# A change to a kernel

A Trainium2 kernel in raw Bass. Each change is traced through the code before it is run; then its result is given, and at the end why.

## The inputs

From the reference program:

~~~python
kernel_name = 'mk_dlrm_tower_d1_rec_r8_b3b4ac'
~~~

The reference program's inputs, by name, type and shape:

~~~text
dense_ctx: float32 [512, 16]
ids: int32 [512, 40]
tbl_0: float32 [1000, 32]
tbl_1: float32 [125000, 32]
tbl_2: float32 [1250, 32]
tbl_3: float32 [1000, 32]
tbl_4: float32 [12500, 32]
tbl_5: float32 [1000, 32]
tbl_6: float32 [125000, 32]
tbl_7: float32 [12500, 32]
tbl_8: float32 [1250, 32]
tbl_9: float32 [125000, 32]
tbl_10: float32 [1250, 32]
tbl_11: float32 [1250, 32]
tbl_12: float32 [1250, 32]
tbl_13: float32 [1000, 32]
tbl_14: float32 [1000, 32]
tbl_15: float32 [12500, 32]
tbl_16: float32 [1250, 32]
tbl_17: float32 [1250, 32]
tbl_18: float32 [1250, 32]
tbl_19: float32 [1250, 32]
tbl_20: float32 [1250, 32]
tbl_21: float32 [12500, 32]
tbl_22: float32 [1250, 32]
tbl_23: float32 [12500, 32]
tbl_24: float32 [1250, 32]
tbl_25: float32 [1000, 32]
tbl_26: float32 [1250, 32]
tbl_27: float32 [1000, 32]
tbl_28: float32 [12500, 32]
tbl_29: float32 [1250, 32]
tbl_30: float32 [125000, 32]
tbl_31: float32 [125000, 32]
tbl_32: float32 [12500, 32]
tbl_33: float32 [1250, 32]
tbl_34: float32 [1250, 32]
tbl_35: float32 [1000, 32]
tbl_36: float32 [1250, 32]
tbl_37: float32 [1000, 32]
tbl_38: float32 [12500, 32]
tbl_39: float32 [1250, 32]
W_top1: float32 [32, 512]
b_top1: float32 [512]
W_top2: float32 [512, 256]
b_top2: float32 [256]
W_top3: float32 [256, 1]
L0_rec_W: float32 [780, 32, 32]
L0_rec_dense_w: float32 [780, 16]
L0_rec_dense_b: float32 [16]
L0_rec_gamma: float32 [16]
L0_rec_beta: float32 [16]
~~~

## The kernel

This version passes the check below.

~~~python
import numpy as np
import concourse.bass as bass
from concourse import mybir
from contextlib import ExitStack
B, F, E, D = 512, 40, 32, 16
CTX = 16
N1, N2 = 512, 256
LN_EPS = 0.001
P = 128
BT = B // P
R = P // E
G = F // R
ROWS_OF = [sum(range(1, j + 1)) for j in range(G)]
NBR = G * (G + 1) // 2
HALVES = 2
BH = B // HALVES
TH = BH // P
CR = 4
NC = -(-NBR // CR)
RAW = 4
PRODS = 3
LAG = 2
RING = 6
XT = 4
HIGH_BITS = 0xFFFFF000
def build(nc, ids, tables, w_nat, w_dense, dense_b, gamma, beta, ctx_in, w1, b1, w2, b2, w3,
          ident_in, sel_in, out):
    fp32, f32r, i32, u32 = mybir.dt.float32, mybir.dt.float32r, mybir.dt.int32, mybir.dt.uint32
    ALU, ACT, AX = mybir.AluOpType, mybir.ActivationFunctionType, mybir.AxisListType
    with ExitStack() as ctx:
        def sb(name, shape, dt=fp32):
            return ctx.enter_context(nc.sbuf_tensor(name, shape, dt))
        def pb(name, shape, dt=fp32):
            return ctx.enter_context(nc.psum_tensor(name, shape, dt))
        def sem(name):
            return ctx.enter_context(nc.semaphore(name))
        w_stack = sb("w_stack", [P, R, NBR, P], f32r)
        x_stack = sb("x_stack", [P, G, R, BH], f32r)
        xT = sb("xT", [P, XT, BH])
        emb = sb("emb", [P, RING, TH, R, E])
        emb_high = sb("emb_high", [P, TH, R, E])
        emb_parts = sb("emb_parts", [P, TH, R, 2, E], f32r)
        wd_sb = sb("wd_sb", [P, NBR * R, D])
        prod = sb("prod", [P, PRODS, R, BH])
        ids_sb = sb("ids_sb", [P, F, BT], i32)
        ident_r = sb("ident_r", [P, P], f32r)
        spread = sb("spread", [P, 4 * R + 2, E], f32r)
        ident_raw = emb_high[:].rearrange("p t r e -> p (t r e)")[:, 0:P]
        ident = ident_r[:].bitcast(fp32)
        early = sb("early", [P, (RAW + 2) * CR * P])
        w_raw = early[:, 0:RAW * CR * P].rearrange("p (u c) -> p u c", u=RAW)
        w_high = early[:, RAW * CR * P:].rearrange("p (u c) -> p u c", u=2)
        w_parts = x_stack[:, G - 2:G].rearrange("p j q b -> p (j q b)").rearrange("p (s u c) -> p s u c", s=2, u=2)
        w_high_r, w_low_r = w_parts[:, 0], w_parts[:, 1]
        w2_sb = early[:, 0:N1 // P * N2].rearrange("p (k n) -> p k n", n=N2)
        a1 = early[:, N1 // P * N2:N1 // P * (N2 + BH)].rearrange("p (k b) -> p k b", b=BH)
        a2 = early[:, N1 // P * (N2 + BH):N1 // P * (N2 + BH) + N2 // P * BH].rearrange("p (k b) -> p k b", b=BH)
        hT = early[:, 5 * CR * P:5 * CR * P + BH]
        catT = early[0:D + CTX, 5 * CR * P + BH:5 * CR * P + 2 * BH]
        y_sb = early[2 * E:2 * E + 1, 5 * CR * P + BH:5 * CR * P + 2 * BH]
        w1_sb = sb("w1_sb", [D + CTX, N1])
        sel = sb("sel", [P, D])
        db_sb = sb("db_sb", [P, 1])
        gcol = sb("gcol", [D + CTX, 1])
        bcol = sb("bcol", [D + CTX, 1])
        b1_sb = sb("b1_sb", [P, N1 // P])
        b2_sb = sb("b2_sb", [P, N2 // P])
        w3_sb = sb("w3_sb", [P, N2 // P])
        h_sb = sb("h_sb", [P, TH, D])
        sq = sb("sq", [P, TH, D])
        var = sb("var", [P, TH])
        std = sb("std", [P, TH])
        rstd = sb("rstd", [P, TH])
        eps = sb("eps", [P, 1])
        cat = sb("cat", [P, BT, D + CTX])
        t_ps = [pb(f"t_ps{i}", [P, R, BH]) for i in range(2)]
        hT_ps = pb("hT_ps", [P, HALVES, BH])
        x_ps = [pb(f"x_ps{i}", [P, 2, BH]) for i in range(2)]
        top_ps = pb("top_ps", [P, BH])
        ids_in = sem("ids_in")
        gathered = [sem(f"gathered{g}") for g in range(HALVES * G)]
        w_in = [sem(f"w_in{i}") for i in range(RAW)]
        w_high_ready = sem("w_high_ready")
        w_split = sem("w_split")
        w_high_kept = sem("w_high_kept")
        w_spread = sem("w_spread")
        w_kept = {e: sem(f"w_kept_{e}") for e in ("act", "dve")}
        ident_kept = sem("ident_kept")
        ident_in_sb = sem("ident_in_sb")
        consts_in = sem("consts_in")
        top_in = sem("top_in")
        memset_done = sem("memset_done")
        high_ready = sem("high_ready")
        x_split = sem("x_split")
        high_kept = sem("high_kept")
        filled = sem("filled")
        kept = sem("kept")
        t_ready = sem("t_ready")
        prod_ready = sem("prod_ready")
        summed = sem("summed")
        h_copied = sem("h_copied")
        centred_ready = sem("centred_ready")
        ln = sem("ln")
        var_ready = sem("var_ready")
        std_ready = sem("std_ready")
        cat_ready = sem("cat_ready")
        cat_turned = sem("cat_turned")
        catT_ready = sem("catT_ready")
        l1_ready = sem("l1_ready")
        a1_ready = sem("a1_ready")
        l2_ready = sem("l2_ready")
        a2_ready = sem("a2_ready")
        y_ready = sem("y_ready")
        y_kept = sem("y_kept")
        stored = sem("stored")
        block = ctx.enter_context(nc.Block())
        NG = HALVES * G
        NS = HALVES * NBR
        FILLS = 2
        ORDER = [(half, J, I) for half in range(HALVES) for J in range(G) for I in range(J + 1)]
        FIRST = [ORDER.index((g // G, g % G, 0)) for g in range(NG)]
        LAST = [ORDER.index((g // G, g % G, g % G)) for g in range(NG)]
        HALF_END = [LAST[G - 1], LAST[NG - 1]]
        AHEAD = 3
        SPLIT_AT, FILL_AT = {}, {}
        for g in range(AHEAD, NG):
            lead = min(5, g % G - 3) if g >= G + 3 else 5
            SPLIT_AT[g] = max(FIRST[g] - lead, FILL_AT[g - 1][1] if g > AHEAD else 0)
            FILL_AT[g] = [min(SPLIT_AT[g] + 1 + k, FIRST[g]) for k in range(FILLS)]
        def split_after_chunk(c):
            return [g for g in range(AHEAD) if c == 4 * (g + 1)]
        def fill_after_chunk(c):
            return [g for g in range(AHEAD) if c == min(4 * (g + 1) + 1, NC - 1)]
        def split_before(s):
            return [g for g in range(AHEAD, NG) if s == SPLIT_AT[g]]
        def fill_before(s, k):
            return [g for g in range(AHEAD, NG) if s == FILL_AT[g][k]]
        KEPT = 5
        def chunk_rows(c):
            return min(CR, NBR - c * CR)
        def copier(c, q):
            return "act" if q < 2 or (q == 2 and c % 2 == 0) else "dve"
        def copied(engine, c, q):
            return sum(copier(*x) == engine for x in ((d, p) for d in range(c + 1) for p in range(R)) if x <= (c, q))
        def w_bank(q):
            return t_ps[q // 2][:, 2 * (q % 2):2 * (q % 2) + 2, :].rearrange("p a b -> p (a b)")
        def keep_spread(c, engine, copy):
            for q in range(R):
                if copier(c, q) == engine:
                    cols = chunk_rows(c) * P
                    copy(w_stack[:, q, c * CR:c * CR + chunk_rows(c), :].rearrange("p k c -> p (k c)"),
                         w_bank(q)[:, 0:cols], R * c + q + 1)
        CONSTS = 16 * R
        TOP = 16 * 10
        def blocks(I, J):
            return R if I < J else R - 1
        LN = 3
        L1, L2 = N1 // P, N2 // P
        PIECES = ([("sums",), ("center",), ("variance",), ("scale",), ("turn",)] + [("layer1", c) for c in range(L1)] +
                  [("layer2", c, k) for c in range(L2) for k in range(L1)] + [("layer3",)])
        TOP_FROM = 1
        def pieces_after(s):
            n = s - HALF_END[0] - LAG - TOP_FROM
            return [PIECES[0]] if s == HALF_END[0] + LAG else [PIECES[n]] if 0 < n < len(PIECES) else []
        def layer_bank(half, layer, c):
            if half < HALVES - 1:
                return top_ps[:]
            return t_ps[c // 2][:, 2 * (c % 2), :] if layer == 1 else x_ps[c][:, 0, :]
        @block.sync
        def _(sp):
            sp.dma_start(ids_sb[:], ids).then_inc(ids_in, 16)
            sp.dma_start(ident_raw, ident_in).then_inc(ident_in_sb, 16)
            for c in range(NC):
                if c >= RAW:
                    sp.wait_ge(w_split, c - RAW + 1)
                sp.dma_start(w_raw[:, c % RAW, 0:chunk_rows(c) * P],
                             w_nat[:, c * CR * P:(c * CR + chunk_rows(c)) * P]).then_inc(w_in[c % RAW], 16)
            for j in range(R):
                sp.dma_start(wd_sb[j * E:(j + 1) * E].rearrange("p k d -> p (k d)"),
                             w_dense[j:j + 1, :].to_broadcast([E, NBR * R * D])).then_inc(consts_in, 16)
            sp.wait_ge(memset_done, 1)
            sp.wait_ge(w_split, NC)
            for dst, src in ((sel[:], sel_in), (db_sb[0:D], dense_b), (gcol[0:D], gamma),
                             (bcol[0:D], beta), (w1_sb[:], w1), (b1_sb[:], b1),
                             (w2_sb, w2.rearrange("(k p) n -> p k n", p=P)), (b2_sb[:], b2),
                             (w3_sb[:], w3),
                             (cat[:, :, D:], ctx_in.rearrange("(t p) c -> p t c", p=P))):
                sp.dma_start(dst, src).then_inc(top_in, 16)
            for half in range(HALVES):
                sp.wait_ge(y_kept, half + 1)
                sp.dma_start(out[:, half * BH:(half + 1) * BH], y_sb).then_inc(stored, 16)
            sp.wait_ge(stored, 16 * HALVES)
        @block.gpsimd
        def _(pool):
            pool.wait_ge(ids_in, 16)
            for g in range(NG):
                half, J = divmod(g, G)
                if g >= RING:
                    pool.wait_ge(x_split, g - RING + 1)
                    pool.wait_ge(filled, FILLS * (g - RING + 1))
                for t in range(TH):
                    for r in range(R):
                        f = J * R + r
                        pool.indirect_dma_start(
                            emb[:, g % RING, t, r, :], None, tables[f],
                            bass.IndirectOffsetOnAxis(ap=ids_sb[:, f, half * TH + t:half * TH + t + 1], axis=0),
                        ).then_inc(gathered[g], 16)
        @block.scalar
        def _(act):
            def keep_high(g):
                act.wait_ge(high_ready, g + 1)
                if g >= 1:
                    act.wait_ge(filled, FILLS * g)
                act.activation(emb_parts[:, :, :, 0, :], emb_high[:], ACT.Copy).then_inc(high_kept, 1)
            def keep_parts(g):
                act.wait_ge(filled, FILLS * g + 1)
                for u in range(2):
                    for place in range(2):
                        act.activation(x_stack[place * 2 * E:(place + 1) * 2 * E, g % G, u::2, :],
                                       x_ps[0][u * 2 * E:(u + 1) * 2 * E], ACT.Copy).then_inc(kept, 1)
            def keep_xT(g):
                act.wait_ge(filled, FILLS * g + 2)
                if g >= XT:
                    act.wait_ge(prod_ready, LAST[g - XT] + 1)
                act.activation(xT[:, g % XT, :], x_ps[1][:, 0, :], ACT.Copy).then_inc(kept, 1)
            def top(half, piece, c=0, k=0):
                if piece == "variance":
                    act.wait_ge(var_ready, half + 1)
                    act.activation(std[:], var[:], ACT.Sqrt, bias=eps[:], scale=1.0 / D).then_inc(std_ready, 1)
                if piece == "turn":
                    act.wait_ge(cat_turned, half + 1)
                    if half == 0:
                        act.wait_ge(top_in, TOP)
                    act.activation(catT, top_ps[0:D + CTX, :], ACT.Identity, bias=bcol[:],
                                   scale=gcol[:]).then_inc(catT_ready, 1)
                if piece == "layer1":
                    act.wait_ge(l1_ready, L1 * half + c + 1)
                    act.activation(a1[:, c, :], layer_bank(half, 1, c), ACT.Relu, bias=b1_sb[:, c:c + 1]).then_inc(a1_ready, 1)
                if piece == "layer2" and k == L1 - 1:
                    act.wait_ge(l2_ready, L2 * half + c + 1)
                    act.activation(a2[:, c, :], layer_bank(half, 2, c), ACT.Relu, bias=b2_sb[:, c:c + 1]).then_inc(a2_ready, 1)
                if piece == "layer3":
                    act.wait_ge(y_ready, half + 1)
                    if half == 1:
                        act.wait_ge(stored, 16)
                    act.activation(y_sb, top_ps[0:1, :], ACT.Copy).then_inc(y_kept, 1)
            act.wait_ge(memset_done, 1)
            act.activation(std[:, 0:1], eps[:], ACT.Sqrt)
            act.wait_ge(ident_in_sb, 16)
            act.activation(ident_r[:], ident_raw, ACT.Copy).then_inc(ident_kept, 1)
            for q in range(R):
                rows = slice(q * E, (q + 1) * E)
                act.activation(spread[rows, 4 * q + 2:4 * q + 4, :], ident_raw[rows, rows].unsqueeze(1).to_broadcast([E, 2, E]),
                               ACT.Copy).then_inc(ident_kept, 1)
            def keep_w_high(c):
                act.wait_ge(w_high_ready, c + 1)
                if c >= 2:
                    act.wait_ge(w_spread, R * (c - 1))
                cols = slice(0, chunk_rows(c) * P)
                act.activation(w_high_r[:, c % 2, cols], w_high[:, c % 2, cols], ACT.Copy).then_inc(w_high_kept, 1)
            def copy_w(dst, src, spread_count):
                act.wait_ge(w_spread, spread_count)
                act.activation(dst, src, ACT.Copy).then_inc(w_kept["act"], 1)
            keep_w_high(0)
            for c in range(NC):
                if c + 1 < NC:
                    keep_w_high(c + 1)
                keep_spread(c, "act", copy_w)
                for g in fill_after_chunk(c):
                    keep_parts(g)
                    keep_xT(g)
                for g in split_after_chunk(c):
                    keep_high(g)
            for s in range(NS):
                for g in split_before(s):
                    keep_high(g)
                for g in fill_before(s, 0):
                    keep_parts(g)
                for g in fill_before(s, 1):
                    keep_xT(g)
                for piece in pieces_after(s):
                    top(0, *piece)
            for piece in PIECES:
                top(1, *piece)
        @block.vector
        def _(dve):
            def split_chunk(c):
                cols = slice(0, chunk_rows(c) * P)
                dve.wait_ge(w_in[c % RAW], 16 * (c // RAW + 1))
                if c >= 2:
                    dve.wait_ge(w_high_kept, c - 1)
                    dve.wait_ge(w_split, c - 1)
                dve.tensor_scalar(w_high[:, c % 2, cols].bitcast(u32), w_raw[:, c % RAW, cols].bitcast(u32),
                                  HIGH_BITS, None, ALU.bitwise_and).then_inc(w_high_ready, 1)
                dve.wait_ge(w_high_ready, c + 1)
                if c >= 2:
                    dve.wait_ge(w_spread, R * (c - 1))
                dve.tensor_tensor(w_low_r[:, c % 2, cols], w_raw[:, c % RAW, cols], w_high[:, c % 2, cols],
                                  ALU.subtract).then_inc(w_split, 1)
            def copy_w(dst, src, spread_count):
                dve.wait_ge(w_spread, spread_count)
                dve.tensor_copy(dst, src).then_inc(w_kept["dve"], 1)
            def split_group(g):
                dve.wait_ge(gathered[g], 16 * R * TH)
                if g >= 1:
                    dve.wait_ge(high_kept, g)
                    dve.wait_ge(x_split, g)
                if g >= 1:
                    dve.wait_ge(filled, FILLS * g)
                x = emb[:, g % RING].rearrange("p t r e -> p (t r) e")
                high = emb_high[:].rearrange("p t r e -> p (t r) e")
                parts = emb_parts[:].rearrange("p t r s e -> p (t r) s e")
                dve.tensor_scalar(high.bitcast(u32), x.bitcast(u32), HIGH_BITS, None,
                                  ALU.bitwise_and).then_inc(high_ready, 1)
                dve.wait_ge(high_ready, g + 1)
                dve.tensor_tensor(parts[:, :, 1, :], x, high, ALU.subtract).then_inc(x_split, 1)
            def top(half, piece, c=0, k=0):
                if piece == "sums":
                    dve.wait_ge(summed, HALF_END[half] + 1)
                    if half == 0:
                        dve.wait_ge(top_in, TOP)
                    dve.tensor_scalar(hT, hT_ps[:, half, :], db_sb[:], None, ALU.add).then_inc(h_copied, 1)
                if piece == "variance":
                    centred = top_ps[:, 0:TH * D].rearrange("p (t d) -> p t d", d=D)
                    dve.wait_ge(centred_ready, half + 1)
                    dve.tensor_copy(h_sb[:], centred).then_inc(ln, 1)
                    dve.wait_ge(ln, LN * half + 1)
                    dve.tensor_tensor(sq[:], h_sb[:], h_sb[:], ALU.mult).then_inc(ln, 1)
                    dve.wait_ge(ln, LN * half + 2)
                    dve.tensor_reduce(var[:], sq[:], AX.X, ALU.add).then_inc(var_ready, 1)
                if piece == "scale":
                    dve.wait_ge(std_ready, half + 1)
                    dve.reciprocal(rstd[:], std[:]).then_inc(ln, 1)
                    dve.wait_ge(ln, LN * half + LN)
                    dve.tensor_tensor(cat[:, half * TH:(half + 1) * TH, 0:D], h_sb[:],
                                      rstd[:].unsqueeze(2).to_broadcast([P, TH, D]), ALU.mult).then_inc(cat_ready, 1)
            dve.memset(spread[:].bitcast(fp32), 0.0)
            dve.memset(hT_ps[:], 0.0)
            dve.memset(db_sb[:], 0.0)
            dve.memset(gcol[:], 1.0)
            dve.memset(bcol[:], 0.0)
            dve.memset(eps[:], LN_EPS).then_inc(memset_done, 1)
            split_chunk(0)
            for c in range(NC):
                if c + 1 < NC:
                    split_chunk(c + 1)
                keep_spread(c, "dve", copy_w)
                for g in split_after_chunk(c):
                    split_group(g)
            for s, (half, J, I) in enumerate(ORDER):
                g = half * G + J
                for ahead in split_before(s):
                    split_group(ahead)
                dve.wait_ge(t_ready, s + 1)
                if I == 0:
                    dve.wait_ge(kept, KEPT * (g + 1))
                if s >= PRODS:
                    dve.wait_ge(summed, s - PRODS + 1)
                n = blocks(I, J)
                dve.tensor_tensor(prod[:, s % PRODS, 0:n, :], t_ps[s % 2][:, 0:n, :],
                                  xT[:, g % XT:g % XT + 1, :].to_broadcast([P, n, BH]), ALU.mult).then_inc(prod_ready, 1)
                for piece in pieces_after(s):
                    top(0, *piece)
            for piece in PIECES:
                top(1, *piece)
        @block.tensor
        def _(pe):
            def fill(g, k):
                if g >= 1:
                    pe.wait_ge(kept, KEPT * g - (1 - k))
                if k == 0:
                    pe.wait_ge(x_split, g + 1)
                    pe.wait_ge(high_kept, g + 1)
                for t in range(TH):
                    cols = slice(t * P, (t + 1) * P)
                    if k == 0:
                        for r in range(0, R, 2):
                            last = pe.matmul(x_ps[0][:, r // 2, cols],
                                             emb_parts[:, t, r:r + 2].rearrange("p r s e -> p (r s e)"),
                                             ident_r[:], start=True, stop=True)
                    else:
                        last = pe.transpose(x_ps[1][:, 0, cols],
                                            emb[:, g % RING, t].rearrange("p r e -> p (r e)"), ident)
                last.then_inc(filled, 1)
            def sum_step(s):
                half, J, I = ORDER[s]
                row = ROWS_OF[J] + I
                pe.wait_ge(prod_ready, s + 1)
                if s == HALF_END[0] + 1:
                    pe.wait_ge(h_copied, 1)
                for q in range(blocks(I, J)):
                    last = pe.matmul(hT_ps[q * E:q * E + D, half, :], wd_sb[:, row * R + q, :], prod[:, s % PRODS, q, :],
                                     start=row == (0 if q < R - 1 else 1), stop=row == (NBR - 1 if q < R - 1 else NBR - 2))
                last.then_inc(summed, 1)
            def top(half, piece, c=0, k=0):
                if piece == "center":
                    pe.wait_ge(h_copied, half + 1)
                    for t in range(TH):
                        last = pe.matmul(top_ps[:, t * D:(t + 1) * D], hT[:, t * P:(t + 1) * P], sel[:], start=True,
                                         stop=True)
                    last.then_inc(centred_ready, 1)
                if piece == "turn":
                    pe.wait_ge(cat_ready, half + 1)
                    for t in range(TH):
                        last = pe.transpose(top_ps[0:D + CTX, t * P:(t + 1) * P], cat[:, half * TH + t, :], ident)
                    last.then_inc(cat_turned, 1)
                if piece == "layer1":
                    if c == 0:
                        pe.wait_ge(catT_ready, half + 1)
                    elif half == 0:
                        pe.wait_ge(a1_ready, c)
                    pe.matmul(layer_bank(half, 1, c), w1_sb[:, c * P:(c + 1) * P], catT, start=True,
                              stop=True).then_inc(l1_ready, 1)
                if piece == "layer2":
                    if c == 0:
                        pe.wait_ge(a1_ready, L1 if half == 0 else L1 * half + k + 1)
                    elif k == 0 and half == 0:
                        pe.wait_ge(a2_ready, c)
                    last = pe.matmul(layer_bank(half, 2, c), w2_sb[:, k, c * P:(c + 1) * P], a1[:, k, :],
                                     start=k == 0, stop=k == L1 - 1)
                    if k == L1 - 1:
                        last.then_inc(l2_ready, 1)
                if piece == "layer3":
                    for k in range(L2):
                        pe.wait_ge(a2_ready, L2 * half + k + 1 if half else L2)
                        last = pe.matmul(top_ps[0:1, :], w3_sb[:, k:k + 1], a2[:, k, :], start=k == 0,
                                         stop=k == L2 - 1)
                    last.then_inc(y_ready, 1)
            pe.wait_ge(ident_kept, 1 + R)
            for c in range(NC):
                cols = slice(0, chunk_rows(c) * P)
                pe.wait_ge(w_high_kept, c + 1)
                pe.wait_ge(w_split, c + 1)
                for q in range(R):
                    if c >= 1:
                        e = copier(c - 1, q)
                        pe.wait_ge(w_kept[e], copied(e, c - 1, q))
                    pe.matmul(w_bank(q)[:, cols], spread[:, 4 * q + 2:4 * q + 6, :].rearrange("p s e -> p (s e)"),
                              w_high_r[:, c % 2, cols], start=True, stop=False)
                    pe.matmul(w_bank(q)[:, cols], spread[:, 4 * q:4 * q + 4, :].rearrange("p s e -> p (s e)"),
                              w_low_r[:, c % 2, cols], start=False, stop=True).then_inc(w_spread, 1)
                for g in fill_after_chunk(c):
                    for k in range(FILLS):
                        fill(g, k)
            for e in w_kept:
                pe.wait_ge(w_kept[e], copied(e, NC - 1, R - 1))
            for s, (half, J, I) in enumerate(ORDER):
                for k in range(FILLS):
                    for g in fill_before(s, k):
                        fill(g, k)
                row = ROWS_OF[J] + I
                if I == 0:
                    pe.wait_ge(kept, KEPT * (half * G + J + 1) - 1)
                if s >= 2:
                    pe.wait_ge(prod_ready, s - 1)
                for q in range(blocks(I, J)):
                    last = pe.matmul(t_ps[s % 2][:, q, :], w_stack[:, q, row, :], x_stack[:, I, q, :],
                                     start=True, stop=True)
                last.then_inc(t_ready, 1)
                if s == LAG:
                    pe.wait_ge(consts_in, CONSTS)
                if s >= LAG:
                    sum_step(s - LAG)
                for piece in pieces_after(s):
                    top(0, *piece)
            for s in range(NS - LAG, NS):
                sum_step(s)
            for piece in PIECES:
                top(1, *piece)
def kernel(**inputs):
    import concourse.bacc as bacc
    from concourse.bass_utils import run_bass_kernel_spmd
    a = {k: np.ascontiguousarray(v) for k, v in inputs.items()}
    arrays = {}
    arrays["ids"] = np.ascontiguousarray(a["ids"].reshape(BT, P, F).transpose(1, 2, 0).astype(np.int32, copy=False))
    for f in range(F):
        arrays[f"tbl_{f}"] = a[f"tbl_{f}"]
    pair = np.full((F, F), -1)
    pair[np.triu_indices(F, 1)] = np.arange(F * (F - 1) // 2)
    w_nat = np.zeros((R, E, NBR, R, E), a["L0_rec_W"].dtype)
    w_dense = np.zeros((R, NBR, R, D), a["L0_rec_dense_w"].dtype)
    for J in range(G):
        for I in range(J + 1):
            for q in range(R):
                for r in range(R):
                    p = pair[I * R + q, J * R + r]
                    if p >= 0:
                        w_nat[q, :, ROWS_OF[J] + I, r, :] = a["L0_rec_W"][p]
                        w_dense[r, ROWS_OF[J] + I, q, :] = a["L0_rec_dense_w"][p]
    arrays["w_nat"] = w_nat.reshape(P, NBR * P)
    arrays["w_dense"] = w_dense.reshape(R, NBR * R * D)
    arrays["dense_b"] = a["L0_rec_dense_b"].reshape(D, 1)
    arrays["gamma"] = a["L0_rec_gamma"].reshape(D, 1)
    arrays["beta"] = a["L0_rec_beta"].reshape(D, 1)
    arrays["ctx_in"] = a["dense_ctx"]
    arrays["w1"] = a["W_top1"]
    arrays["b1"] = np.ascontiguousarray(a["b_top1"].reshape(N1 // P, P).T)
    arrays["w2"] = a["W_top2"]
    arrays["b2"] = np.ascontiguousarray(a["b_top2"].reshape(N2 // P, P).T)
    arrays["w3"] = np.ascontiguousarray(a["W_top3"].reshape(N2 // P, P).T)
    arrays["ident_in"] = np.eye(P, dtype=np.float32)
    arrays["sel_in"] = np.concatenate([np.eye(E, D, dtype=np.float32) -
                                       np.where(np.arange(E)[:, None] < D, np.float32(1 / D), np.float32(0))] * R, axis=0)
    nc = bacc.Bacc("TRN2", target_bir_lowering=False, num_devices=1)
    ap = {n: nc.dram_tensor(n, v.shape, mybir.dt.from_np(v.dtype), kind="ExternalInput").ap() for n, v in arrays.items()}
    out = nc.dram_tensor("out", (B, 1), mybir.dt.float32, kind="ExternalOutput").ap()
    tables = [ap.pop(f"tbl_{f}") for f in range(F)]
    build(nc, tables=tables, out=out.rearrange("b o -> o b"), **ap)
    r = run_bass_kernel_spmd(nc, [arrays], core_ids=[0])
    return r.results[0]["out"]
~~~

## The check

Each version is built for the chip and then run in the instruction-level simulator with its race detector on. The run must end, and the outputs must be finite and agree with the reference within bounds. A version can fail by a data race, a semaphore race, a deadlock, NaN or inf, wrong values, a read of memory that it has not written, or a refusal by the build. The simulator fills memory that was never written with NaN and refuses most reads of bytes that still belong to an earlier tile. The race detector takes semaphore waits and drains, with what follows from them, as order. Queue order serves between TensorE's matmuls and transposes, except in the row-tile case below; on another engine it does not order a compute instruction's write after an earlier compute instruction's read, whatever the distance. It also counts as data races, when nothing orders them, two engines on one PSUM bank and 32-partition quadrant, reads included; two matmuls from different row tiles of one tiling mode into one bank and quadrant; and two Pool instructions in which different Q7 cores both read or both write the same 16 partitions, the cores being counted from each operand's start partition. A wait on an engine's compute instruction covers its earlier compute instructions. Most reads of SBUF or PSUM bytes last written under another tensor's name are refused, padding included.

## Change 1, to the kernel above

~~~diff
--- before.py
+++ after.py
@@ -124,7 +124,7 @@
         AHEAD = 3
         SPLIT_AT, FILL_AT = {}, {}
         for g in range(AHEAD, NG):
-            lead = min(5, g % G - 3) if g >= G + 3 else 5
+            lead = min(5, max(0, g % G - 3)) if g >= G + 3 else 5
             SPLIT_AT[g] = max(FIRST[g] - lead, FILL_AT[g - 1][1] if g > AHEAD else 0)
             FILL_AT[g] = [min(SPLIT_AT[g] + 1 + k, FIRST[g]) for k in range(FILLS)]
         def split_after_chunk(c):
@@ -155,13 +155,14 @@
         def blocks(I, J):
             return R if I < J else R - 1
         LN = 3
+        PAUSE = 0
         L1, L2 = N1 // P, N2 // P
         PIECES = ([("sums",), ("center",), ("variance",), ("scale",), ("turn",)] + [("layer1", c) for c in range(L1)] +
                   [("layer2", c, k) for c in range(L2) for k in range(L1)] + [("layer3",)])
-        TOP_FROM = 1
+        LAYERS = PIECES.index(("layer1", 0))
+        PIECES_AFTER = {HALF_END[0] + LAG + n + (PAUSE if n >= LAYERS else 0): [piece] for n, piece in enumerate(PIECES)}
         def pieces_after(s):
-            n = s - HALF_END[0] - LAG - TOP_FROM
-            return [PIECES[0]] if s == HALF_END[0] + LAG else [PIECES[n]] if 0 < n < len(PIECES) else []
+            return PIECES_AFTER.get(s, [])
         def layer_bank(half, layer, c):
             if half < HALVES - 1:
                 return top_ps[:]
~~~

### Trace

1. Hunks.
 - Hunk 1: `lead` gains `max(0, g % G - 3)`. It feeds `SPLIT_AT` and `FILL_AT`, and so x_ps, x_stack, xT and emb_parts timing.
 - Hunk 2: `TOP_FROM` goes. `PAUSE = 0`, `LAYERS` and the dict `PIECES_AFTER` replace the arithmetic in `pieces_after`. Touched by timing: top_ps, hT, h_sb, cat, a1, a2, y_sb and semaphores h_copied, centred_ready, var_ready, std_ready, cat_ready and later ones.

2. Constants: G = 10, R = 4, NBR = 55, NG = 20, NS = 110, HALF_END = [54, 109], LAG = 2. PIECES has 5 + 4 + 8 + 1 = 18 entries.

3. Does `lead` change? The clamp sits under `g >= G + 3`, so g runs 13 to 19 and `g % G - 3` is 0 to 6, never negative. `max(0, ...)` returns the same number. g = 13: FIRST 61, lead 0, split at 61, fills at 61 and 61. g = 14: FIRST 65, split 64, fills 65 and 65. g = 19: lead 5 as before. The schedule of splits and fills is identical.

4. Names. `HALF_END` and `LAG` exist before the dict is built. `PIECES.index(("layer1", 0))` is 5. Nothing else printed reads `TOP_FROM`. With PAUSE 0 the keys are 56 + n, n from 0 to 17: distinct, 56 to 73, all below NS, so each piece comes up once on each of PE, ACT and DVE.

5. Old placement: sums at s = 56; s = 57 gave n = 0 and nothing; center at 58, layer3 at 74. New: sums 56, center 57, variance 58, scale 59, turn 60, layer1 61–64, layer2 65–72, layer3 73. Every piece after sums moves one step earlier, and no wait is removed.

6. Can the shorter sums-to-center distance hang? PE step 56 runs `sum_step(54)`, bringing summed to 55. DVE in step 56 forms prod 56, then `dve.wait_ge(summed, HALF_END[half] + 1)`, needing 55, and increments h_copied. PE step 57 runs `sum_step(55)`, already carrying `pe.wait_ge(h_copied, 1)`, before center waits for the same value. DVE step 56 needs t_ready 57, incremented in PE step 56, and nothing from PE step 57. No cycle.

7. Later pieces, by step. DVE variance at 58 needs center from PE 57; ACT variance at 58 needs var_ready from DVE 58. DVE scale at 59 needs std_ready from ACT 58. PE turn at 60 needs cat_ready from DVE 59; ACT turn at 60 needs PE 60. PE layer1 c = 0 at 61 needs catT_ready from ACT 60; c = 3 at 64 needs a1_ready 3 from ACT 63. Layer2 at 65 needs a1_ready 4 from ACT 64; c = 1, k = 0 at 69 needs a2_ready 1 from ACT 68. Layer3 at 73 needs a2_ready 2 from ACT 72. Each dependence points to an earlier step or to an engine whose same-step piece precedes it.

8. Does the new alignment collide with fills? Step 61 now holds group 13's split and fills plus layer1 c = 0. The order is DVE split, ACT keep_high, PE fill, ACT keep_parts and keep_xT, then DVE's product; pieces come last on each engine. keep_xT(13) waits prod_ready LAST[9] + 1 = 55, long satisfied. Step 65 (group 14, layer2) has the same shape; keep_xT(14) needs prod_ready 56.

9. top_ps hazards. The PSUM tensors fill 2 + 2 + 1 + 2 + 1 = 8 banks, top_ps alone in its bank. Center is its first write. Turn overwrites after cat_ready, which follows DVE's copy of centred. Layer1 c = 0 follows catT_ready, each later c follows ACT's read through a1_ready, layer2 c = 1 follows a2_ready. Interleaved t_ps and hT_ps matmuls cannot clear its accumulation bits: the Trainium skill limits a clear to one bank and the written quadrants.

10. hT_ps: does half 1 write the bank while DVE reads half 0? `if s == HALF_END[0] + 1: pe.wait_ge(h_copied, 1)` still guards the first half-1 matmul.

11. Constants and half 1. cat's context and the weights are covered by DVE's `top_in` wait in sums, reached by PE through h_copied and cat_ready; ACT waits itself at turn. hT's rewrite in half 1 follows summed 110, which covers center's PE reads. a1's rewrite follows l1_ready 5, issued on PE after half 0's layer2. `y_sb` keeps `act.wait_ge(stored, 16)`.

12. Weighing: the clamp does nothing and the pieces move up one step under unchanged waits. The riskiest access is center reading hT one step after DVE writes it; `pe.wait_ge(h_copied, half + 1)` closes it. The forecast is a pass.

Verdict before the run: it passes the check (chance of passing: 96 in 100).

### Result

The version passed the check.

## Why change 1 passed

A near version deadlocked:

~~~text
DeadlockException: Deadlock detected!
simulate(): machine quiescent with 40 timeline(s) still parked — deadlock:
  core 0 I-1474: parked on SemWait { wait: SyncWait { sync_type: semaphore, id: 143, ant_name: Some("summed"), wait_mode: sem_ge_imm, wait_value: Some(55), wait_reg: None }, receive_overhead_ns: 11 }
  core 0 I-2664: parked on SemWait { wait: SyncWait { sync_type: semaphore, id: 144, ant_name: Some("h_copied"), wait_mode: sem_ge_imm, wait_value: Some(1), wait_reg: None }, receive_overhead_ns: 29 }
[cut]
~~~

From that version to this one:

~~~diff
--- before.py
+++ after.py
@@ -125,5 +125,5 @@
         SPLIT_AT, FILL_AT = {}, {}
         for g in range(AHEAD, NG):
-            lead = min(5, g % G - 3) if g >= G + 3 else 5
+            lead = min(5, max(0, g % G - 3)) if g >= G + 3 else 5
             SPLIT_AT[g] = max(FIRST[g] - lead, FILL_AT[g - 1][1] if g > AHEAD else 0)
             FILL_AT[g] = [min(SPLIT_AT[g] + 1 + k, FIRST[g]) for k in range(FILLS)]
@@ -156,14 +156,12 @@
             return R if I < J else R - 1
         LN = 3
+        PAUSE = 0
         L1, L2 = N1 // P, N2 // P
         PIECES = ([("sums",), ("center",), ("variance",), ("scale",), ("turn",)] + [("layer1", c) for c in range(L1)] +
                   [("layer2", c, k) for c in range(L2) for k in range(L1)] + [("layer3",)])
-        PER_STEP = 1
         LAYERS = PIECES.index(("layer1", 0))
+        PIECES_AFTER = {HALF_END[0] + LAG + n + (PAUSE if n >= LAYERS else 0): [piece] for n, piece in enumerate(PIECES)}
         def pieces_after(s):
-            n = s - HALF_END[0] - LAG
-            if n < LAYERS:
-                return PIECES[max(n, 0):n + 1]
-            return PIECES[LAYERS + (n - LAYERS) * PER_STEP:][:PER_STEP]
+            return PIECES_AFTER.get(s, [])
         def layer_bank(half, layer, c):
             if half < HALVES - 1:
~~~

The fragile place is which step each piece falls on, because PE, ACT and DVE each run the pieces in their own stream and `sums` waits for the whole first half. `PIECES_AFTER` holds only keys 56 to 73, and `return PIECES_AFTER.get(s, [])` gives an empty list elsewhere. At step 56, PE's `sum_step(54)` brings summed to 55, so `dve.wait_ge(summed, HALF_END[half] + 1)` can pass. PE meets its h_copied waits only from step 57.

The near version returned `PIECES[max(n, 0):n + 1]` for every n below 5. With 18 pieces and n below -1, the end index is negative and counts from the back. At s = 38, n = -18 and the slice `PIECES[0:-17]` is `[("sums",)]`; at s = 39 it also holds center.

DVE therefore parks at step 38 on summed 55. PE, having run `sum_step(0)` to `sum_step(37)` (summed 38), parks on h_copied 1 in center at step 39. The printed part of the message names those two waits and values, though not the engines or the steps.

The deciding rule comes from the code: Python's negative slice end, and the two waits that then face each other. The `lead` hunk changes no value.

On a chip. No chip run of this version is shown, and a pass in the simulator leaves that open.

The trace in hindsight. Step 4 decided it: keys "distinct, 56 to 73", each piece issued once; step 6 then showed that the summed and h_copied waits do not face each other. Recounted, step 5's old placement (center 58, layer3 74), step 3's split and fill steps and step 9's eight banks hold.

Step 8 is false in "Step 65 (group 14, layer2) has the same shape": step 65 holds group 14's fills only, its split being at 64, as step 3 had it. The order argued there still stands.

The run settles the shortened sums-to-center distance and the overlap of pieces with fills in the simulator. No step rested on left-out lines.

To carry over. When a schedule helper picks list items by slicing with a computed offset, evaluate it at the steps before the window opens, where a negative end counts from the back and can issue pieces early. Then check that each engine's first wait can be met at that step.
